# A change to a kernel

A Trainium2 kernel in Tile for eight cores. Each change is traced through the code before it is run; then its result is given, and at the end why.

## The inputs

From the reference program:

~~~python
kernel_name = 'mk_cond_seq_d2_seqx_r2_1871d7'
~~~

The reference program's inputs, by name, type and shape, before any split over the cores:

~~~text
x: bfloat16 [8, 512, 576]
cond_1152: bfloat16 [8, 576]
L0_cond_W_qkv: bfloat16 [576, 1728]
L0_cond_b_qkv: bfloat16 [1728]
L0_cond_W_proj: bfloat16 [576, 576]
L0_cond_b_proj: bfloat16 [576]
L0_cond_W_fc1: bfloat16 [576, 2304]
L0_cond_b_fc1: bfloat16 [2304]
L0_cond_W_fc2: bfloat16 [2304, 576]
L0_cond_b_fc2: bfloat16 [576]
L0_cond_W_ada: bfloat16 [576, 3456]
L0_cond_b_ada: bfloat16 [3456]
L1_cond_P: bfloat16 [576, 64]
L1_cond_W: bfloat16 [2016, 576]
L1_cond_b: bfloat16 [2016]
~~~

## The kernel

This version passes the check below. Lines that stand in the diff are not repeated here, as marked.

~~~python
import numpy as np
import concourse.bass as bass
from concourse import mybir
from concourse.libnrt import (
    PhysicalAddress,
    get_dma_mask_from_physical,
    logical_to_physical_core_id,
)
BF = mybir.dt.bfloat16
F32 = mybir.dt.float32
U32 = mybir.dt.uint32
ALU = mybir.AluOpType
ACT = mybir.ActivationFunctionType
L, C, H, D, FF, R = 512, 576, 16, 36, 2304, 64
NV = 2016
EPS = 1e-6
def input_shard_spec():
    return {
        "x": (("core_a", "core_b", "hbm"), None, None),
        "cond_1152": (("core_a", "core_b", "hbm"), None),
    }
def _kw(j):
    return 128 if j < 4 else 64
def _kb(j):
    return 128 if j < 4 else 65
def kernel(tc, ins, outs):
    nc = tc.nc
    V, S, G, T = nc.vector, nc.scalar, nc.gpsimd, nc.tensor
    x, c = ins["x"], ins["cond_1152"]
# ... lines 30 to 44 stand in the diff
        tc.sbuf_pool(name="qr", bufs=2) as qp,
        tc.psum_pool(name="pa", bufs=2) as pa,
# ... lines 47 to 154 stand in the diff
            pv = pa.tile([128, 2, 512], F32, name="pv", tag="ss")
            for n in range(2):
                for k in range(5):
                    T.matmul(pv[:, n, 0:288], lhsT=hT[0:_kb(k), k, t * 128:(t + 1) * 128],
# ... lines 159 to 241 stand in the diff
        Zs = wt([64, 64], F32, "Zs")
        V.tensor_scalar(ev[:], N2[:], 1.0 / 24, None, ALU.mult)
# ... lines 244 to 438 stand in the diff
~~~

## The check

Each version is built for the chip and then run in the instruction-level simulator with its race detector on. The run must end, and the outputs must be finite and agree with the reference within bounds. A version can fail by a data race, a semaphore race, a deadlock, NaN or inf, wrong values, a read of memory that it has not written, or a refusal by the build. The simulator fills memory that was never written with NaN and refuses most reads of bytes that still belong to an earlier tile. Tile gives a tile its slot at its first write; tiles of one tag take their slots in the order in which the code first writes them, while other ready work may be reordered; a deadlock over slots is found when the kernel is built.

## Change 1, to the kernel above

~~~diff
--- before.py
+++ after.py
@@ -30,15 +30,16 @@
     out = outs[0]
     eye = np.eye(128, dtype=np.float32)
     iu = np.triu(np.ones((64, 64), np.float32), 1)
-    consts = np.zeros((128, 128 + 64 * 4 + 64), np.float32)
+    consts = np.zeros((128, 128 + 64 * 3), np.float32)
     consts[:, :128] = eye
     consts[:64, 128:192] = iu
     consts[:64, 192:256] = iu + 0.5 * np.eye(64)
-    consts[:64, 256:320] = 1.5 * np.eye(64) - 0.0
-    consts[:64, 320:384] = iu.T
+    consts[:64, 256:320] = 1.5 * np.eye(64)
     consts_d = nc.inline_tensor(consts, "consts_f")
     offs = np.array([[64 + i * 63 - i * (i - 1) // 2 - i - 1] for i in range(64)], np.uint32)
     offs_d = nc.inline_tensor(offs, "offs_c")
+    TAGS = {"hT": "a", "x3T": "a", "WL": "g", "gT": "g", "Wqkv": "h", "W2": "h",
+            "WadaB": "i", "W1": "i", "xt": "e"}
     with (
         tc.sbuf_pool(name="w", bufs=1) as wp,
         tc.sbuf_pool(name="s2", bufs=2) as s2,
@@ -47,108 +48,148 @@
         tc.psum_pool(name="pb", bufs=1) as pb,
         tc.tile_pool(name="dr", bufs=1, space=bass.MemoryType.DRAM) as dp,
     ):
-        TAGS = {"hT": "a", "x2b": "a", "oT": "b", "x3": "b", "xT": "c", "x2p": "c", "xh": "d", "o": "d",
-                "xt": "e", "ob": "e", "sce": "f", "vj": "f", "WL": "g", "gT": "g", "Wqkv": "h", "W2": "h",
-                "WadaB": "i", "W1": "i"}
         def wt(shape, dt, name):
             return wp.tile(shape, dt, name=name, tag=TAGS.get(name, name))
         xt = wt([128, 4, C], BF, "xt")
-        scb = wt([128, C], BF, "cb")
-        con = wt([128, 384 + 64], F32, "con")
+        crow = wt([1, C], BF, "crow")
+        con = wt([128, 320], F32, "con")
         off_s = wt([64, 1], U32, "off_s")
         WadaA = wt([128, 5, 2 * C], BF, "WadaA")
         WadaB = wt([128, 5, 4 * C], BF, "WadaB")
         Wqkv = wt([128, 5, 3 * C], BF, "Wqkv")
         Wpr = wt([128, 5, C], BF, "Wpr")
-        b2r = wt([1, C], BF, "b2r")
+        b2b = wt([128, C], BF, "b2b")
         P = wt([128, 5, R], BF, "P")
         WL = wt([126, 16, C], BF, "WL")
         bL = wt([126, 16], BF, "bL")
-        def load_w(t, w, b, c0, c1, eng):
-            eng.dma_start(out=t[:, 0:4, :], in_=w[0:512, c0:c1].rearrange("(k p) c -> p k c", p=128))
-            eng.dma_start(out=t[0:64, 4, :], in_=w[512:576, c0:c1])
-            eng.dma_start(out=t[64:65, 4, :], in_=b[c0:c1].rearrange("(o c) -> o c", o=1))
+        def load_w(t, w, b, c0, c1, o, eng):
+            n = c1 - c0
+            eng.dma_start(out=t[:, 0:4, o:o + n], in_=w[0:512, c0:c1].rearrange("(k p) c -> p k c", p=128))
+            eng.dma_start(out=t[0:64, 4, o:o + n], in_=w[512:576, c0:c1])
+            eng.dma_start(out=t[64:65, 4, o:o + n], in_=b[c0:c1].rearrange("(o c) -> o c", o=1))
+        wada, bada = ins["L0_cond_W_ada"], ins["L0_cond_b_ada"]
+        wqkv, bqkv = ins["L0_cond_W_qkv"], ins["L0_cond_b_qkv"]
+        Pd = ins["L1_cond_P"]
         nc.sync.dma_start(out=xt[:], in_=x[0].rearrange("(t p) c -> p t c", p=128))
-        nc.sync.dma_start(out=scb[:], in_=c.broadcast_to([128, C]))
-        nc.sync.dma_start(out=con[:, 0:448], in_=consts_d[:, :])
-        nc.sync.dma_start(out=off_s[:], in_=offs_d[:, :])
-        load_w(WadaA, ins["L0_cond_W_ada"], ins["L0_cond_b_ada"], 0, 2 * C, nc.sync)
-        load_w(Wqkv, ins["L0_cond_W_qkv"], ins["L0_cond_b_qkv"], 0, 3 * C, nc.sync)
-        load_w(WadaB, ins["L0_cond_W_ada"], ins["L0_cond_b_ada"], 2 * C, 6 * C, nc.sync)
-        load_w(Wpr, ins["L0_cond_W_proj"], ins["L0_cond_b_proj"], 0, C, nc.sync)
-        Pd = ins["L1_cond_P"]
-        nc.sync.dma_start(out=P[:, 0:4, :], in_=Pd[0:512, :].rearrange("(k p) c -> p k c", p=128))
-        nc.sync.dma_start(out=P[0:64, 4, :], in_=Pd[512:576, :])
+        nc.sync.dma_start(out=crow[:], in_=c[:, :])
+        nc.scalar.dma_start(out=con[:], in_=consts_d[:, :])
+        nc.scalar.dma_start(out=P[:, 0:4, :], in_=Pd[0:512, :].rearrange("(k p) c -> p k c", p=128))
+        nc.scalar.dma_start(out=P[0:64, 4, :], in_=Pd[512:576, :])
+        load_w(WadaA, wada, bada, 0, 2 * C, 0, nc.sync)
+        load_w(Wqkv, wqkv, bqkv, 0, 2 * C, 0, nc.sync)
+        load_w(Wqkv, wqkv, bqkv, 2 * C, 3 * C, 2 * C, nc.sync)
+        load_w(WadaB, wada, bada, 2 * C, 6 * C, 0, nc.sync)
+        load_w(Wpr, ins["L0_cond_W_proj"], ins["L0_cond_b_proj"], 0, C, 0, nc.sync)
         nc.sync.dma_start(out=WL[:], in_=ins["L1_cond_W"].rearrange("(p t) c -> p t c", t=16))
         nc.sync.dma_start(out=bL[:], in_=ins["L1_cond_b"].rearrange("(p t) -> p t", t=16))
-        nc.sync.dma_start(out=b2r[:], in_=ins["L0_cond_b_fc2"].rearrange("(o c) -> o c", o=1))
+        nc.sync.dma_start(out=off_s[:], in_=offs_d[:, :])
+        nc.sync.dma_start(out=b2b[:], in_=ins["L0_cond_b_fc2"].rearrange("(o c) -> o c", o=1).broadcast_to([128, C]))
         idf = con[:, 0:128]
+        id64 = con[0:64, 0:64]
         mSU = con[0:64, 128:192]
         mN = con[0:64, 192:256]
         I15 = con[0:64, 256:320]
-        mSL = con[0:64, 320:384]
+        ones_b = wt([128, 128], BF, "ones_b")
+        G.memset(ones_b[:], 1.0)
+        ones_f = wt([128, 128], F32, "ones_f")
+        G.memset(ones_f[:], 1.0)
+        mhalf = wt([128, 4], F32, "mhalf")
+        G.memset(mhalf[:], -0.5)
         idb = wt([128, 128], BF, "idb")
         G.tensor_copy(idb[:], idf)
-        ones_b = wt([128, 128], BF, "ones_b")
-        G.memset(ones_b[:], 1.0)
-        sce = wt([128, C], F32, "sce")
-        scs = wt([128, C], F32, "scs")
-        scv = wt([128, C], BF, "scv")
-        S.activation(sce[:], scb[:], ACT.Exp, scale=-1.0)
+        scT = wt([128, 5], BF, "scT")
+        scF = wt([128, 5], F32, "scF")
+        sce = wt([128, 5], F32, "sce")
+        pcol = pb.tile([128, 5], F32, name="pcol", tag="qr")
+        V.memset(pcol[:, 4:5], 0.0)
+        for j in range(5):
+            T.matmul(pcol[0:_kw(j), j:j + 1], lhsT=crow[0:1, j * 128:j * 128 + _kw(j)], rhs=ones_b[0:1, 0:1], start=True, stop=True)
+        S.activation(sce[:], pcol[:], ACT.Exp, scale=-1.0)
         V.tensor_scalar(sce[:], sce[:], 1.0, None, ALU.add)
         V.reciprocal(sce[:], sce[:])
-        V.tensor_tensor(scs[:], scb[:], sce[:], ALU.mult)
-        V.tensor_copy(scv[:], scs[:])
-        scT = wt([128, 5], BF, "scT")
-        G.memset(scT[:, 4:5], 0.0)
-        G.memset(scT[64:65, 4:5], 1.0)
-        pcol = pb.tile([128, 512], F32, name="pcol", tag="qr")
-        for j in range(5):
-            T.matmul(pcol[0:_kw(j), j:j + 1], lhsT=scv[0:1, j * 128:j * 128 + _kw(j)], rhs=ones_b[0:1, 0:1], start=True, stop=True)
-        V.tensor_copy(scT[:, 0:4], pcol[:, 0:4])
-        V.tensor_copy(scT[0:64, 4:5], pcol[0:64, 4:5])
+        V.tensor_tensor(scF[:], pcol[:], sce[:], ALU.mult)
+        V.tensor_copy(scT[:], scF[:])
+        V.memset(scT[64:65, 4:5], 1.0)
+        scB = wt([128, 5, 128], BF, "scB")
+        G.tensor_copy(scB[:], scT[:, :, None].broadcast_to([128, 5, 128]))
         ada = wt([128, 6, 5], F32, "ada")
-        def ada_segs(segs):
-            for s in segs:
-                pt = pb.tile([128, 512], F32, name="pada", tag="qr")
-                for j in range(5):
-                    w = _kw(j)
-                    for k in range(5):
-                        T.matmul(pt[0:w, j:j + 1], lhsT=(WadaA if s < 2 else WadaB)[0:_kb(k), k, (s % 2 if s < 2 else s - 2) * C + j * 128:(s % 2 if s < 2 else s - 2) * C + j * 128 + w],
-                                 rhs=scT[0:_kb(k), k:k + 1], start=(k == 0), stop=(k == 4))
-                if s in (1, 4):
-                    V.tensor_scalar(ada[:, s, 0:4], pt[:, 0:4], 1.0, None, ALU.add)
-                    V.tensor_scalar(ada[0:64, s, 4:5], pt[0:64, 4:5], 1.0, None, ALU.add)
-                else:
-                    V.tensor_copy(ada[:, s, 0:4], pt[:, 0:4])
-                    V.tensor_copy(ada[0:64, s, 4:5], pt[0:64, 4:5])
-        ada_segs((0, 1))
+        def ada_col(s):
+            W_, o_ = (WadaA, s * C) if s < 2 else (WadaB, (s - 2) * C)
+            pt = pb.tile([128, 5], F32, name="pada", tag="qr")
+            for j in range(5):
+                w = _kw(j)
+                for k in range(5):
+                    T.matmul(pt[0:w, j:j + 1], lhsT=W_[0:_kb(k), k, o_ + j * 128:o_ + j * 128 + w],
+                             rhs=scT[0:_kb(k), k:k + 1], start=(k == 0), stop=(k == 4))
+            if s in (1, 4):
+                V.tensor_scalar(ada[:, s, 0:4], pt[:, 0:4], 1.0, None, ALU.add)
+                V.tensor_scalar(ada[0:64, s, 4:5], pt[0:64, 4:5], 1.0, None, ALU.add)
+            else:
+                V.tensor_copy(ada[:, s, 0:4], pt[:, 0:4])
+                V.tensor_copy(ada[0:64, s, 4:5], pt[0:64, 4:5])
+        def halves(ap):
+            return ap.rearrange("p (n c) -> p n c", n=2)
+        def ada_row(s, name):
+            g = wt([128, C], BF, name)
+            o_ = (s - 2) * C
+            pt = pa.tile([128, 2, 512], F32, name="pgr", tag="ss")
+            for n in range(2):
+                for k in range(5):
+                    T.matmul(pt[:, n, 0:288], lhsT=scB[0:_kb(k), k, :],
+                             rhs=WadaB[0:_kb(k), k, o_ + n * 288:o_ + (n + 1) * 288], start=(k == 0), stop=(k == 4))
+            S.activation(halves(g[:]), pt[:, :, 0:288], ACT.Copy)
+            return g
+        ada_col(0)
+        ada_col(1)
+        CP = 640
         hT = wt([128, 5, L], BF, "hT")
-        xT = wt([128, 5, L], BF, "xT")
-        oT = wt([128, 5, L], BF, "oT")
+        oT = wt([128, 4, 5, 128], BF, "oT")
         h2T = wt([128, 5, L], BF, "h2T")
-        for t in (hT, oT, h2T):
+        for t in (hT, h2T):
             G.memset(t[64:65, 4, :], 1.0)
+        st = wt([128, 8, 2, 6], F32, "st")
+        mv = wt([128, 8, 2], F32, "mv")
+        rs = wt([128, 8], F32, "rs")
+        def ln_rows(dst, src, t0, nt, sl):
+            for t in range(t0, t0 + nt):
+                for g in range(2):
+                    V.bn_stats(st[:, sl + t, g, :], src[:, t, g * 288:(g + 1) * 288])
+                V.bn_aggr(mv[:, sl + t, :], st[:, sl + t, :, :])
+            a, b = sl + t0, sl + t0 + nt
+            V.tensor_scalar(rs[:, a:b], mv[:, a:b, 1], EPS, None, ALU.add)
+            G.tensor_tensor(rs[:, a:b], rs[:, a:b], mhalf[:, 0:nt], ALU.pow)
+            for t in range(t0, t0 + nt):
+                V.tensor_scalar(dst[:, t, :], src[:, t, :], mv[:, sl + t, 0:1], rs[:, sl + t:sl + t + 1], ALU.subtract, ALU.mult)
+        def mod_T(dst, src, t0, nt, s_sc, s_sh):
+            for j in range(5):
+                w = _kw(j)
+                pt = pa.tile([128, L], BF, name="ptr", tag="mm")
+                for t in range(nt):
+                    T.transpose(pt[0:w, t * 128:(t + 1) * 128], src[:, t0 + t, j * 128:j * 128 + w], idb[:])
+                V.tensor_scalar(dst[0:w, j, t0 * 128:(t0 + nt) * 128], pt[0:w, 0:nt * 128],
+                                ada[0:w, s_sc, j:j + 1], ada[0:w, s_sh, j:j + 1], ALU.mult, ALU.add)
         xh = wt([128, 4, C], BF, "xh")
-        st = wt([128, 4, 2, 6], F32, "st")
-        mv = wt([128, 4, 2], F32, "mv")
-        rs = wt([128, 4], F32, "rs")
-        for t in range(4):
-            for g in range(2):
-                V.bn_stats(st[:, t, g, :], xt[:, t, g * 288:(g + 1) * 288])
-            V.bn_aggr(mv[:, t, :], st[:, t, :, :])
-        V.tensor_scalar(rs[:], mv[:, :, 1], EPS, None, ALU.add)
-        mhalf = wt([128, 4], F32, "mhalf")
-        G.memset(mhalf[:], -0.5)
-        G.tensor_tensor(rs[:], rs[:], mhalf[:], ALU.pow)
-        for t in range(4):
-            V.tensor_scalar(xh[:, t, :], xt[:, t, :], mv[:, t, 0:1], rs[:, t:t + 1], ALU.subtract, ALU.mult)
-        for j in range(5):
-            w = _kw(j)
-            pt = pa.tile([128, L], BF, name="ptr", tag="mm")
-            for t in range(4):
-                T.transpose(pt[0:w, t * 128:(t + 1) * 128], xh[:, t, j * 128:j * 128 + w], idb[:])
-            V.tensor_scalar(hT[0:w, j, :], pt[0:w, :], ada[0:w, 1, j:j + 1], ada[0:w, 0, j:j + 1], ALU.mult, ALU.add)
+        ln_rows(xh, xt, 0, 4, 0)
+        mod_T(hT, xh, 0, 4, 1, 0)
+        qkd = wt([128, 9, L], BF, "qkd")
+        qkp = [wt([128, 8, L], BF, "qp"), wt([128, 8, L], BF, "kp")]
+        done = set()
+        sent = set()
+        nd = 0
+        for m in (0, 4, 5, 1, 6, 2, 7, 3, 8):
+            pq = pa.tile([128, L], F32, name="pq", tag="mm")
+            for k in range(5):
+                T.matmul(pq[:], lhsT=Wqkv[0:_kb(k), k, m * 128:(m + 1) * 128], rhs=hT[0:_kb(k), k, :], start=(k == 0), stop=(k == 4))
+            V.tensor_copy(qkd[:, m, :], pq[:])
+            for sec in range(2):
+                for h in range(H):
+                    r0 = sec * C + 36 * h
+                    a, b = max(r0, m * 128), min(r0 + 36, (m + 1) * 128)
+                    if a < b:
+                        p = 64 * (h % 2) + a - r0
+                        eng = nc.sync if nd % 2 else nc.gpsimd
+                        nd += 1
+                        eng.dma_start(out=qkp[sec][p:p + b - a, h // 2, :], in_=qkd[a - m * 128:b - m * 128, m, :])
         va = wt([128, 4, H, 37], BF, "va")
         G.memset(va[:, :, :, 36:37], 1.0)
         for t in range(4):
@@ -159,83 +200,199 @@
                              rhs=Wqkv[0:_kb(k), k, 2 * C + n * 288:2 * C + (n + 1) * 288], start=(k == 0), stop=(k == 4))
             V.tensor_copy(va[:, t, :, 0:36].rearrange("p (n h) d -> p n h d", n=2),
                           pv[:, :, 0:288].rearrange("p n (h d) -> p n h d", d=36))
-        Wpad = wt([128, 5, 2 * H * 64], BF, "Wpad")
-        G.memset(Wpad[:], 0.0)
-        for k in range(5):
-            (G if k < 2 else V).tensor_copy(Wpad[0:_kb(k), k, :].rearrange("p (h e) -> p h e", e=64)[:, :, 0:36],
-                                            Wqkv[0:_kb(k), k, 0:2 * C].rearrange("p (h d) -> p h d", d=36))
-        o = wt([128, 4, C], BF, "o")
-        for hp in range(8):
-            qk = []
-            for w0 in (0, C):
-                pq = pa.tile([128, L], F32, name="pq", tag="mm")
-                for k in range(5):
-                    T.matmul(pq[:], lhsT=Wpad[0:_kb(k), k, (w0 // C) * 1024 + hp * 128:(w0 // C) * 1024 + (hp + 1) * 128], rhs=hT[0:_kb(k), k, :], start=(k == 0), stop=(k == 4))
-                sb = s2.tile([128, L], BF, name="qk%d" % (w0 > 0))
-                V.tensor_copy(sb[:], pq[:])
-                qk.append(sb)
-            qT, kT = qk
-            pT = s2.tile([128, 4, 2, L], BF, name="pT")
-            for kt in range(4):
-                ps = pa.tile([128, 2, 512], F32, name="ps", tag="ss")
-                for e in range(2):
-                    T.matmul(ps[:, e, :], lhsT=kT[64 * e:64 * e + 36, kt * 128:(kt + 1) * 128],
-                             rhs=qT[64 * e:64 * e + 36, :], start=True, stop=True)
-                S.activation(pT[:, kt, :, :], ps[:], ACT.Exp, scale=1.0 / 6.0)
-            po = pb.tile([128, 4, 2, 37], F32, name="po")
-            for qt in range(4):
-                for e in range(2):
-                    for kt in range(4):
-                        T.matmul(po[:, qt, e, :], lhsT=pT[:, kt, e, qt * 128:(qt + 1) * 128],
-                                 rhs=va[:, kt, 2 * hp + e, :], start=(kt == 0), stop=(kt == 3))
-            rc = s2.tile([128, 4, 2, 1], F32, name="rc")
-            V.reciprocal(rc[:], po[:, :, :, 36:37])
-            V.tensor_tensor(o[:, :, hp * 72:(hp + 1) * 72].rearrange("p t (e d) -> p t e d", e=2),
-                            po[:, :, :, 0:36], rc[:].broadcast_to([128, 4, 2, 36]), ALU.mult)
+        def sq(name, dt=F32):
+            return qp.tile([64, 64], dt, name=name)
+        def mm64(lhsT, rhs, name):
+            pt = pb.tile([64, 64], F32, name=name, tag="qr")
+            T.matmul(pt[:], lhsT=lhsT, rhs=rhs, start=True, stop=True)
+            return pt
+        def tr64(src, name):
+            pt = pb.tile([64, 64], F32, name=name, tag="qr")
+            T.transpose(pt[:], src, id64)
+            return pt
+        Pf = wt([128, 5, R], F32, "Pf")
+        G.tensor_copy(Pf[:, 0:4, :], P[:, 0:4, :])
+        G.tensor_copy(Pf[0:64, 4, :], P[0:64, 4, :])
+        PT = wt([64, C], F32, "PT")
+        pt = pa.tile([64, 1024], F32, name="ppt", tag="ss")
         for j in range(5):
             w = _kw(j)
-            pt = pa.tile([128, L], BF, name="ptr", tag="mm")
-            for t in range(4):
-                T.transpose(pt[0:w, t * 128:(t + 1) * 128], xt[:, t, j * 128:j * 128 + w], idb[:])
-            V.tensor_copy(xT[0:w, j, :], pt[0:w, :])
-        ada_segs((2, 3, 4, 5))
+            T.transpose(pt[:, j * 128:j * 128 + w], Pf[0:w, j, :], idf[0:w, 0:w])
+        S.activation(PT[:, 0:512], pt[:, 0:512], ACT.Copy)
+        S.activation(PT[:, 512:576], pt[:, 512:576], ACT.Copy)
+        pG = pb.tile([64, 64], F32, name="pG", tag="qr")
+        for j in range(5):
+            T.matmul(pG[:], lhsT=Pf[0:_kw(j), j, :], rhs=Pf[0:_kw(j), j, :], start=(j == 0), stop=(j == 4))
+        Gm = wt([64, 64], F32, "Gram")
+        V.tensor_copy(Gm[:], pG[:])
+        jk = wt([64, 64], F32, "jk")
+        dg = wt([64, 1], F32, "dg")
+        V.tensor_tensor(jk[:], Gm[:], id64, ALU.mult)
+        V.tensor_reduce(dg[:], jk[:], mybir.AxisListType.X, ALU.add)
+        G.tensor_tensor(dg[:], dg[:], mhalf[0:64, 0:1], ALU.pow)
+        Wm, Wt_ = sq("Wm"), sq("Wt")
+        V.tensor_scalar(Wm[:], id64, dg[:], None, ALU.mult)
+        V.tensor_copy(Wt_[:], Wm[:])
+        for it in range(7):
+            p1 = mm64(Gm[:], Wt_[:], "p1")
+            t1 = sq("t1")
+            V.tensor_copy(t1[:], p1[:])
+            p2 = mm64(Wt_[:], t1[:], "p2")
+            ct = sq("ct")
+            V.tensor_tensor(ct[:], p2[:], mN, ALU.mult)
+            V.tensor_tensor(ct[:], I15, ct[:], ALU.subtract)
+            pw = pb.tile([64, 2, 64], F32, name="pw", tag="qr")
+            T.matmul(pw[:, 0, :], lhsT=ct[:], rhs=Wm[:], start=True, stop=True)
+            T.matmul(pw[:, 1, :], lhsT=Wm[:], rhs=ct[:], start=True, stop=True)
+            Wb = qp.tile([64, 2, 64], F32, name="Wb")
+            V.tensor_copy(Wb[:], pw[:])
+            Wm, Wt_ = Wb[:, 0, :], Wb[:, 1, :]
+        U = wt([128, 5, R], BF, "U")
+        Q1 = wt([64, 2, 64], F32, "Q1")
+        UT = wt([64, C], BF, "UT")
+        pu = pa.tile([128, 1024], F32, name="pu", tag="ss")
+        for j in range(5):
+            w = _kw(j)
+            T.matmul(pu[0:w, j * 64:(j + 1) * 64], lhsT=PT[:, j * 128:j * 128 + w], rhs=Wt_, start=True, stop=True)
+        T.matmul(pu[0:64, 512:576], lhsT=Wt_, rhs=PT[:, 0:64], start=True, stop=True)
+        V.tensor_copy(Q1[:, 0, :], pu[0:64, 0:64])
+        V.tensor_copy(Q1[:, 1, :], pu[0:64, 512:576])
+        S.activation(U[:, 0:4, :], pu[:, 0:256].rearrange("p (k r) -> p k r", k=4), ACT.Copy)
+        S.activation(U[0:64, 4, :], pu[0:64, 256:320], ACT.Copy)
+        put = pa.tile([64, 2, 512], F32, name="put", tag="ss")
+        for n in range(2):
+            T.matmul(put[:, n, 0:288], lhsT=Wt_, rhs=PT[:, n * 288:(n + 1) * 288], start=True, stop=True)
+        S.activation(halves(UT[:]), put[:, :, 0:288], ACT.Copy)
+        VV = Q1
+        sg = None
+        NSW = 12
+        for it in range(NSW + 1):
+            jj = sq("jj")
+            d = qp.tile([64, 1], F32, name="d")
+            V.tensor_tensor(jj[:], VV[:, 0, :], id64, ALU.mult)
+            V.tensor_reduce(d[:], jj[:], mybir.AxisListType.X, ALU.add)
+            sg = qp.tile([64, 1], F32, name="sg")
+            V.tensor_scalar(sg[:], d[:], 0.0, 2.0, ALU.is_ge, ALU.mult)
+            if it == NSW:
+                V.tensor_scalar(sg[:], sg[:], -1.0, None, ALU.add)
+                break
+            u = qp.tile([64, 1], F32, name="u")
+            V.scalar_tensor_tensor(u[:], sg[:], -1.0, d[:], ALU.add, ALU.add)
+            V.reciprocal(u[:], u[:])
+            Us = sq("Us")
+            V.scalar_tensor_tensor(Us[:], VV[:, 0, :], u[:], mSU, ALU.mult, ALU.mult)
+            LT = sq("LT")
+            G.tensor_tensor(LT[:], VV[:, 1, :], mSU, ALU.mult)
+            pv2 = pb.tile([64, 2, 64], F32, name="pv2", tag="qr")
+            T.matmul(pv2[:, 0, :], lhsT=LT[:], rhs=Us[:], start=True, stop=True)
+            T.matmul(pv2[:, 1, :], lhsT=Us[:], rhs=LT[:], start=True, stop=True)
+            VV = qp.tile([64, 2, 64], F32, name="VV")
+            V.tensor_tensor(VV[:], Q1[:], pv2[:], ALU.subtract)
+        o = wt([128, 4, CP], BF, "o")
+        G.memset(o[:, :, C:CP], 1.0)
+        qT, kT = qkp
+        HQ = 256
+        def attention(hf):
+            q0 = hf * HQ
+            for hp in range(8):
+                pT = s2.tile([128, 2, 2, 2, HQ], BF, name="pT")
+                for kk in range(2):
+                    ps = pa.tile([128, 2, 2, HQ], F32, name="ps", tag="ss")
+                    for i in range(2):
+                        kt = 2 * kk + i
+                        for e in range(2):
+                            T.matmul(ps[:, e, i, :], lhsT=kT[64 * e:64 * e + 36, hp, kt * 128:(kt + 1) * 128],
+                                     rhs=qT[64 * e:64 * e + 36, hp, q0:q0 + HQ], start=True, stop=True)
+                    S.activation(pT[:, kk], ps[:], ACT.Exp, scale=1.0 / 6.0)
+                po = pb.tile([128, 2, 2, 37], F32, name="po")
+                for qt in range(2):
+                    for e in range(2):
+                        for kt in range(4):
+                            T.matmul(po[:, qt, e, :], lhsT=pT[:, kt // 2, e, kt % 2, qt * 128:(qt + 1) * 128],
+                                     rhs=va[:, kt, 2 * hp + e, :], start=(kt == 0), stop=(kt == 3))
+                rc = s2.tile([128, 2, 2, 1], F32, name="rc")
+                V.reciprocal(rc[:], po[:, :, :, 36:37])
+                V.tensor_tensor(o[:, 2 * hf:2 * hf + 2, hp * 72:(hp + 1) * 72].rearrange("p t (e d) -> p t e d", e=2),
+                                po[:, :, :, 0:36], rc[:].broadcast_to([128, 2, 2, 36]), ALU.mult)
+        attention(0)
+        attention(1)
+        ada_col(3)
+        ada_col(4)
+        ga = ada_row(2, "ga")
+        G.tensor_tensor(Wpr[:, 0:4, :], Wpr[:, 0:4, :], ga[:, None, :].broadcast_to([128, 4, C]), ALU.mult)
+        G.tensor_tensor(Wpr[0:65, 4, :], Wpr[0:65, 4, :], ga[0:65, :], ALU.mult)
+        gm = ada_row(5, "gm")
         W1 = wt([128, 5, FF], BF, "W1")
         W2 = wt([128, 18, C], BF, "W2")
-        load_w(W1, ins["L0_cond_W_fc1"], ins["L0_cond_b_fc1"], 0, FF, nc.sync)
+        load_w(W1, ins["L0_cond_W_fc1"], ins["L0_cond_b_fc1"], 0, FF, 0, nc.sync)
         nc.sync.dma_start(out=W2[:], in_=ins["L0_cond_W_fc2"].rearrange("(k p) c -> p k c", p=128))
+        G.tensor_tensor(b2b[:], b2b[:], gm[:], ALU.mult)
+        for k in range(0, 18, 6):
+            G.tensor_tensor(W2[:, k:k + 6, :], W2[:, k:k + 6, :], gm[:, None, :].broadcast_to([128, 6, C]), ALU.mult)
+        x2 = wt([128, 4, C], BF, "x2")
+        x2p = wt([128, 4, C], BF, "x2p")
+        xh2 = wt([128, 4, C], BF, "xh2")
+        def proj(t0, nt):
+            for t in range(t0, t0 + nt):
+                pt = pa.tile([128, 5, 128], BF, name="pot", tag="mm")
+                for j in range(5):
+                    T.transpose(pt[:, j, :], o[:, t, j * 128:(j + 1) * 128], idb[:])
+                S.activation(oT[:, t], pt[:], ACT.Copy)
+                pp = pa.tile([128, 2, 512], F32, name="pp", tag="ss")
+                for n in range(2):
+                    for k in range(5):
+                        T.matmul(pp[:, n, 0:288], lhsT=oT[0:_kb(k), t, k, :], rhs=Wpr[0:_kb(k), k, n * 288:(n + 1) * 288],
+                                 start=(k == 0), stop=(k == 4))
+                V.tensor_tensor(halves(x2[:, t, :]), pp[:, :, 0:288], halves(xt[:, t, :]), ALU.add)
+                G.tensor_tensor(x2p[:, t, :], x2[:, t, :], b2b[:], ALU.add)
+            ln_rows(xh2, x2, t0, nt, 4)
+            mod_T(h2T, xh2, t0, nt, 4, 3)
+        proj(0, 2)
+        proj(2, 2)
+        gT = wt([128, 18, L], BF, "gT")
+        def fc1(t0, nt):
+            a, b = t0 * 128, (t0 + nt) * 128
+            for m in range(0, 18, 2):
+                p1 = pa.tile([128, 2, HQ], F32, name="pf1", tag="mm")
+                for i in range(2):
+                    for k in range(5):
+                        T.matmul(p1[:, i, :], lhsT=W1[0:_kb(k), k, (m + i) * 128:(m + i + 1) * 128], rhs=h2T[0:_kb(k), k, a:b],
+                                 start=(k == 0), stop=(k == 4))
+                S.activation(gT[:, m:m + 2, a:b], p1[:], ACT.Gelu_apprx_tanh)
+        fc1(0, 2)
+        fc1(2, 2)
+        scd = wt([128, C], F32, "scd")
+        scs = wt([126, C], F32, "scs")
+        psc = pa.tile([128, 2, 512], F32, name="psc", tag="ss")
+        for j in range(5):
+            w = _kw(j)
+            G.tensor_scalar(scd[0:w, j * 128:j * 128 + w], idf[0:w, 0:w], scF[0:w, j:j + 1], None, ALU.mult)
+            T.matmul(psc[0:126, j // 4, (j % 4) * 128:(j % 4) * 128 + w], lhsT=ones_f[0:w, 0:126], rhs=scd[0:w, j * 128:j * 128 + w], start=True, stop=True)
+        S.activation(scs[:, 0:512], psc[0:126, 0, :], ACT.Copy)
+        S.activation(scs[:, 512:576], psc[0:126, 1, 0:64], ACT.Copy)
         v = wt([126, 16], F32, "v")
         vj = wt([126, C], F32, "vj")
         for t in range(16):
-            V.tensor_tensor(vj[:], WL[:, t, :], scs[0:126, :], ALU.mult)
-            V.tensor_reduce(v[:, t:t + 1], vj[:], mybir.AxisListType.X, ALU.add)
+            V.tensor_tensor_reduce(out=vj[:], in0=WL[:, t, :], in1=scs[:], scale=1.0, scalar=0.0, op0=ALU.mult, op1=ALU.add,
+                                   accum_out=v[:, t:t + 1])
         V.tensor_tensor(v[:], v[:], bL[:], ALU.add)
         vd = dp.tile([64 + NV + 64, 1], F32, name="vd")
         zz = wt([1, 64], F32, "zz")
-        V.memset(zz[:], 0.0)
+        G.memset(zz[:], 0.0)
         nc.sync.dma_start(out=vd[0:64, :].rearrange("n o -> o n"), in_=zz[:])
         nc.sync.dma_start(out=vd[64 + NV:, :].rearrange("n o -> o n"), in_=zz[:])
         nc.sync.dma_start(out=vd[64:64 + NV, :].rearrange("(p t) o -> p (t o)", t=16), in_=v[:])
         Au = wt([64, 64], F32, "Au")
         G.indirect_dma_start(out=Au[:], out_offset=None, in_=vd[:, :],
                              in_offset=bass.IndirectOffsetOnAxis(ap=off_s[:, 0:1], axis=0))
-        def sq(name, dt=F32):
-            return qp.tile([64, 64], dt, name=name)
-        def pq64(lhsT, rhs, name):
-            pt = pb.tile([64, 64], F32, name=name, tag="qr")
-            T.matmul(pt[:], lhsT=lhsT, rhs=rhs, start=True, stop=True)
-            return pt
-        def tr64(src, name):
-            pt = pb.tile([64, 64], F32, name=name, tag="qr")
-            T.transpose(pt[:], src, idf[0:64, 0:64])
-            return pt
         SC = 2.0 ** -10
         V.scalar_tensor_tensor(Au[:], Au[:], SC, mSU, ALU.mult, ALU.mult)
         pAT = tr64(Au[:], "pAT")
         B = wt([64, 64], F32, "B")
         V.tensor_tensor(B[:], Au[:], pAT[:], ALU.subtract)
         N = wt([64, 64], F32, "N")
-        V.tensor_copy(N[:], pq64(B[:], B[:], "pN")[:])
-        pN2 = pq64(N[:], N[:], "pN2")
+        V.tensor_copy(N[:], mm64(B[:], B[:], "pN")[:])
+        pN2 = mm64(N[:], N[:], "pN2")
         N2 = wt([64, 64], F32, "N2")
         V.tensor_copy(N2[:], pN2[:])
         ev = wt([64, 64], F32, "ev")
@@ -244,195 +401,55 @@
         V.scalar_tensor_tensor(ev[:], N[:], -0.5, ev[:], ALU.mult, ALU.add)
         V.tensor_scalar(Zs[:], N2[:], 1.0 / 120, None, ALU.mult)
         V.scalar_tensor_tensor(Zs[:], N[:], -1.0 / 6, Zs[:], ALU.mult, ALU.add)
-        V.tensor_tensor(Zs[:], Zs[:], idf[0:64, 0:64], ALU.add)
-        pod = pq64(B[:], Zs[:], "pod")
-        E = sq("E")
-        F = sq("F")
-        V.tensor_tensor(E[:], ev[:], pod[:], ALU.subtract)
-        V.tensor_tensor(F[:], ev[:], pod[:], ALU.add)
+        V.tensor_tensor(Zs[:], Zs[:], id64, ALU.add)
+        pod = mm64(B[:], Zs[:], "pod")
+        EF = qp.tile([64, 2, 64], F32, name="EF")
+        V.tensor_tensor(EF[:, 0, :], ev[:], pod[:], ALU.subtract)
+        V.tensor_tensor(EF[:, 1, :], ev[:], pod[:], ALU.add)
         for it in range(10):
             pe = pb.tile([64, 2, 64], F32, name="pe", tag="qr")
-            T.matmul(pe[:, 0, :], lhsT=F[:], rhs=E[:], start=True, stop=True)
-            T.matmul(pe[:, 1, :], lhsT=E[:], rhs=F[:], start=True, stop=True)
-            E2, F2 = sq("E"), sq("F")
-            V.scalar_tensor_tensor(E2[:], E[:], 2.0, pe[:, 0, :], ALU.mult, ALU.add)
-            V.scalar_tensor_tensor(F2[:], F[:], 2.0, pe[:, 1, :], ALU.mult, ALU.add)
-            E, F = E2, F2
-        Pf = wt([128, 5, R], F32, "Pf")
-        V.tensor_copy(Pf[:, 0:4, :], P[:, 0:4, :])
-        V.tensor_copy(Pf[0:64, 4, :], P[0:64, 4, :])
-        PT = wt([64, 5, 128], F32, "PT")
-        for j in range(5):
-            w = _kw(j)
-            pt = pb.tile([64, 128], F32, name="ppt", tag="qr")
-            T.transpose(pt[:, 0:w], Pf[0:w, j, :], idf[0:w, 0:w])
-            V.tensor_copy(PT[:, j, 0:w], pt[:, 0:w])
-        pG = pb.tile([64, 64], F32, name="pG", tag="qr")
-        for j in range(5):
-            T.matmul(pG[:], lhsT=Pf[0:_kw(j), j, :], rhs=Pf[0:_kw(j), j, :], start=(j == 0), stop=(j == 4))
-        Gm = wt([64, 64], F32, "Gram")
-        V.tensor_copy(Gm[:], pG[:])
-        jk = wt([64, 64], F32, "jk")
-        dg = wt([64, 1], F32, "dg")
-        V.tensor_tensor(jk[:], Gm[:], idf[0:64, 0:64], ALU.mult)
-        V.tensor_reduce(dg[:], jk[:], mybir.AxisListType.X, ALU.add)
-        S.activation(dg[:], dg[:], ACT.Ln)
-        S.activation(dg[:], dg[:], ACT.Exp, scale=-0.5)
-        Wm, Wt_ = sq("Wm"), sq("Wt")
-        V.tensor_scalar(Wm[:], idf[0:64, 0:64], dg[:], None, ALU.mult)
-        V.tensor_copy(Wt_[:], Wm[:])
-        for it in range(7):
-            p1 = pq64(Gm[:], Wt_[:], "p1")
-            t1 = sq("t1")
-            V.tensor_copy(t1[:], p1[:])
-            p2 = pq64(Wt_[:], t1[:], "p2")
-            ct = sq("ct")
-            V.tensor_tensor(ct[:], p2[:], mN, ALU.mult)
-            V.tensor_tensor(ct[:], I15, ct[:], ALU.subtract)
-            pw = pb.tile([64, 2, 64], F32, name="pw", tag="qr")
-            T.matmul(pw[:, 0, :], lhsT=ct[:], rhs=Wm[:], start=True, stop=True)
-            T.matmul(pw[:, 1, :], lhsT=Wm[:], rhs=ct[:], start=True, stop=True)
-            Wm, Wt_ = sq("Wm"), sq("Wt")
-            V.tensor_copy(Wm[:], pw[:, 0, :])
-            V.tensor_copy(Wt_[:], pw[:, 1, :])
-        U = wt([128, 5, R], BF, "U")
-        Q1 = wt([64, 64], F32, "Q1")
-        UT = wt([64, C], BF, "UT")
-        for j in range(5):
-            w = _kw(j)
-            pt = pb.tile([128, 64], F32, name="pu", tag="qr")
-            T.matmul(pt[0:w, :], lhsT=PT[:, j, 0:w], rhs=Wt_[:], start=True, stop=True)
-            V.tensor_copy(U[0:w, j, :], pt[0:w, :])
-            if j == 0:
-                V.tensor_copy(Q1[:], pt[0:64, :])
-            p2 = pb.tile([64, 128], F32, name="put", tag="qr")
-            T.matmul(p2[:, 0:w], lhsT=Wt_[:], rhs=PT[:, j, 0:w], start=True, stop=True)
-            V.tensor_copy(UT[:, j * 128:j * 128 + w], p2[:, 0:w])
-        Q1T = wt([64, 64], F32, "Q1T")
-        V.tensor_copy(Q1T[:], tr64(Q1[:], "pq1t")[:])
-        Vm, VmT = Q1, Q1T
-        sg = None
-        for it in range(13):
-            jj = sq("jj")
-            d = qp.tile([64, 1], F32, name="d")
-            V.tensor_tensor(jj[:], Vm[:], idf[0:64, 0:64], ALU.mult)
-            V.tensor_reduce(d[:], jj[:], mybir.AxisListType.X, ALU.add)
-            sg = qp.tile([64, 1], F32, name="sg")
-            V.tensor_scalar(sg[:], d[:], 0.0, 2.0, ALU.is_ge, ALU.mult)
-            V.tensor_scalar(sg[:], sg[:], -1.0, None, ALU.add)
-            if it == 12:
-                break
-            u = qp.tile([64, 1], F32, name="u")
-            V.tensor_tensor(u[:], d[:], sg[:], ALU.add)
-            V.reciprocal(u[:], u[:])
-            Us = sq("Us")
-            V.scalar_tensor_tensor(Us[:], Vm[:], u[:], mSU, ALU.mult, ALU.mult)
-            LT = sq("LT")
-            V.tensor_tensor(LT[:], VmT[:], mSU, ALU.mult)
-            pv2 = pb.tile([64, 2, 64], F32, name="pv2", tag="qr")
-            T.matmul(pv2[:, 0, :], lhsT=LT[:], rhs=Us[:], start=True, stop=True)
-            T.matmul(pv2[:, 1, :], lhsT=Us[:], rhs=LT[:], start=True, stop=True)
-            Vm, VmT = sq("Vm"), sq("VmT")
-            V.tensor_tensor(Vm[:], Q1[:], pv2[:, 0, :], ALU.subtract)
-            V.tensor_tensor(VmT[:], Q1T[:], pv2[:, 1, :], ALU.subtract)
+            T.matmul(pe[:, 0, :], lhsT=EF[:, 1, :], rhs=EF[:, 0, :], start=True, stop=True)
+            T.matmul(pe[:, 1, :], lhsT=EF[:, 0, :], rhs=EF[:, 1, :], start=True, stop=True)
+            E2 = qp.tile([64, 2, 64], F32, name="EF")
+            V.scalar_tensor_tensor(E2[:], EF[:], 2.0, pe[:], ALU.mult, ALU.add)
+            EF = E2
         UTs = wt([64, C], BF, "UTs")
         V.tensor_scalar(UTs[:], UT[:], sg[:], None, ALU.mult)
         Fs = wt([64, 64], BF, "Fs")
-        V.tensor_copy(Fs[:], F[:])
+        V.tensor_copy(Fs[:], EF[:, 1, :])
         Gf = wt([64, C], BF, "Gf")
         pg = pa.tile([128, 2, 512], F32, name="pg", tag="ss")
         for n in range(2):
             T.matmul(pg[0:64, n, 0:288], lhsT=Fs[:], rhs=UTs[:, n * 288:(n + 1) * 288], start=True, stop=True)
-        V.tensor_scalar(Gf[:].rearrange("p (n c) -> p n c", n=2), pg[0:64, :, 0:288], sg[:], None, ALU.mult)
-        x2b = wt([128, 5, L], BF, "x2b")
-        for j in range(5):
-            w = _kw(j)
-            pt = pa.tile([128, L], BF, name="ptr", tag="mm")
+        V.tensor_scalar(halves(Gf[:]), pg[0:64, :, 0:288], sg[:], None, ALU.mult)
+        x3 = wt([128, 4, CP], BF, "x3")
+        G.memset(x3[:, :, C:CP], 0.0)
+        ob = wt([128, 4, C], BF, "ob")
+        x3T = wt([128, 4, 5, 128], BF, "x3T")
+        zT = wt([64, 4, 128], BF, "zT")
+        for t in range(4):
+            ts = slice(t * 128, (t + 1) * 128)
+            pf = pa.tile([128, 2, 512], F32, name="pf2", tag="ss")
+            for n in range(2):
+                for k in range(18):
+                    T.matmul(pf[:, n, 0:288], lhsT=gT[:, k, ts], rhs=W2[:, k, n * 288:(n + 1) * 288], start=(k == 0), stop=(k == 17))
+            V.tensor_tensor(halves(x3[:, t, 0:C]), pf[:, :, 0:288], halves(x2p[:, t, :]), ALU.add)
+            pt = pa.tile([128, 5, 128], BF, name="px", tag="mm")
+            for j in range(5):
+                T.transpose(pt[:, j, :], x3[:, t, j * 128:(j + 1) * 128], idb[:])
+            S.activation(x3T[:, t], pt[:], ACT.Copy)
+            pz = pa.tile([64, 128], F32, name="pz", tag="mm")
+            for j in range(5):
+                T.matmul(pz[:], lhsT=U[0:_kw(j), j, :], rhs=x3T[0:_kw(j), t, j, :], start=(j == 0), stop=(j == 4))
+            V.tensor_copy(zT[:, t, :], pz[:])
+            pr = pa.tile([128, 2, 512], F32, name="pr", tag="ss")
+            for n in range(2):
+                T.matmul(pr[:, n, 0:288], lhsT=zT[:, t, :], rhs=Gf[:, n * 288:(n + 1) * 288], start=True, stop=True)
+            V.tensor_tensor(halves(ob[:, t, :]), pr[:, :, 0:288], halves(x3[:, t, 0:C]), ALU.add)
+        gath = wt([128, 4, 8, C], BF, "gath")
+        with tc.collective(replica_groups=[list(range(8))], shared_outs=[gath[:]], sems=4) as cc:
             for t in range(4):
-                T.transpose(pt[0:w, t * 128:(t + 1) * 128], o[:, t, j * 128:j * 128 + w], idb[:])
-            V.tensor_copy(oT[0:w, j, :], pt[0:w, :])
-        for j in range(5):
-            w = _kw(j)
-            pp = pa.tile([128, L], F32, name="pp", tag="mm")
-            for k in range(5):
-                T.matmul(pp[0:w, :], lhsT=Wpr[0:_kb(k), k, j * 128:j * 128 + w], rhs=oT[0:_kb(k), k, :], start=(k == 0), stop=(k == 4))
-            V.scalar_tensor_tensor(x2b[0:w, j, :], pp[0:w, :], ada[0:w, 2, j:j + 1], xT[0:w, j, :], ALU.mult, ALU.add)
-        xc = wt([128, 5, L], BF, "xc")
-        sqr = wt([128, 5, L], BF, "sqr")
-        pm = pa.tile([128, L], F32, name="pm", tag="mm")
-        for j in range(5):
-            T.matmul(pm[:], lhsT=ones_b[0:_kw(j), :], rhs=x2b[0:_kw(j), j, :], start=(j == 0), stop=(j == 4))
-        for j in range(5):
-            w = _kw(j)
-            V.scalar_tensor_tensor(xc[0:w, j, :], pm[0:w, :], -1.0 / C, x2b[0:w, j, :], ALU.mult, ALU.add)
-            V.tensor_tensor(sqr[0:w, j, :], xc[0:w, j, :], xc[0:w, j, :], ALU.mult)
-        pvv = pa.tile([128, L], F32, name="pvv", tag="mm")
-        for j in range(5):
-            T.matmul(pvv[:], lhsT=ones_b[0:_kw(j), :], rhs=sqr[0:_kw(j), j, :], start=(j == 0), stop=(j == 4))
-        rst = wt([128, L], F32, "rst")
-        rsb = wt([128, L], BF, "rsb")
-        V.tensor_scalar(rst[:], pvv[:], 1.0 / C, EPS, ALU.mult, ALU.add)
-        S.activation(rst[:], rst[:], ACT.Ln)
-        S.activation(rsb[:], rst[:], ACT.Exp, scale=-0.5)
-        for j in range(5):
-            w = _kw(j)
-            V.tensor_tensor(xc[0:w, j, :], xc[0:w, j, :], rsb[0:w, :], ALU.mult)
-            V.tensor_scalar(h2T[0:w, j, :], xc[0:w, j, :], ada[0:w, 4, j:j + 1], ada[0:w, 3, j:j + 1], ALU.mult, ALU.add)
-        pb2 = pb.tile([128, 512], F32, name="pb2", tag="qr")
-        for j in range(5):
-            T.matmul(pb2[0:_kw(j), j:j + 1], lhsT=b2r[0:1, j * 128:j * 128 + _kw(j)], rhs=ones_b[0:1, 0:1], start=True, stop=True)
-        gb = wt([128, 5], F32, "gb")
-        V.tensor_tensor(gb[:, 0:4], pb2[:, 0:4], ada[:, 5, 0:4], ALU.mult)
-        V.tensor_tensor(gb[0:64, 4:5], pb2[0:64, 4:5], ada[0:64, 5, 4:5], ALU.mult)
-        x2p = wt([128, 5, L], BF, "x2p")
-        for j in range(5):
-            w = _kw(j)
-            V.tensor_scalar(x2p[0:w, j, :], x2b[0:w, j, :], gb[0:w, j:j + 1], None, ALU.add)
-        gT = wt([128, 18, L], BF, "gT")
-        for m in range(18):
-            p1 = pa.tile([128, L], F32, name="pf1", tag="mm")
-            for k in range(5):
-                T.matmul(p1[:], lhsT=W1[0:_kb(k), k, m * 128:(m + 1) * 128], rhs=h2T[0:_kb(k), k, :], start=(k == 0), stop=(k == 4))
-            S.activation(gT[:, m, :], p1[:], ACT.Gelu_apprx_tanh)
-        x3 = wt([128, 5, L], BF, "x3")
-        for j in range(5):
-            w = _kw(j)
-            p2 = pa.tile([128, L], F32, name="pf2", tag="mm")
-            for k in range(18):
-                T.matmul(p2[0:w, :], lhsT=W2[:, k, j * 128:j * 128 + w], rhs=gT[:, k, :], start=(k == 0), stop=(k == 17))
-            V.scalar_tensor_tensor(x3[0:w, j, :], p2[0:w, :], ada[0:w, 5, j:j + 1], x2p[0:w, j, :], ALU.mult, ALU.add)
-        pz = pa.tile([64, L], F32, name="pz", tag="mm")
-        for j in range(5):
-            T.matmul(pz[:], lhsT=U[0:_kw(j), j, :], rhs=x3[0:_kw(j), j, :], start=(j == 0), stop=(j == 4))
-        zT = wt([64, L], BF, "zT")
-        V.tensor_copy(zT[:], pz[:])
-        ob = wt([128, 4, C], BF, "ob")
-        for t in range(4):
-            pf = pa.tile([128, 2, 512], F32, name="pf", tag="ss")
-            ts = slice(t * 128, (t + 1) * 128)
-            for n, js, w in ((0, (0, 1, 2), 384), (1, (3, 4), 192)):
-                T.matmul(pf[:, n, 0:w], lhsT=zT[:, ts], rhs=Gf[:, n * 384:n * 384 + w], start=True, stop=False)
-                for i, j in enumerate(js):
-                    kw = _kw(j)
-                    T.matmul(pf[:, n, i * 128:i * 128 + kw], lhsT=x3[0:kw, j, ts], rhs=idb[0:kw, 0:kw], start=False, stop=(i == len(js) - 1))
-            V.tensor_copy(ob[:, t, 0:384], pf[:, 0, 0:384])
-            V.tensor_copy(ob[:, t, 384:576], pf[:, 1, 0:192])
-        gath = dp.tile([128, 7, 4 * C], BF, name="gath")
-        with tc.collective(replica_groups=[list(range(8))], shared_outs=[gath[:]], sems=1) as cc:
-            for arm in tc.SwitchCoreId([mybir.EngineType.Pool]):
-                rank = arm.logical % 8
-                root = logical_to_physical_core_id(arm.logical - rank, arm.node_id_4, trn_type="TRN2")
-                if rank == 0:
-                    cc.wait_entry_barrier(synchronizes=[gath[:]])
-                    total = 0
-                    for r in range(1, 8):
-                        src = logical_to_physical_core_id(arm.logical + r, arm.node_id_4, trn_type="TRN2")
-                        total += bin(get_dma_mask_from_physical(src, root)).count("1")
-                    cc.wait_inc(cc.sems[0], total, acquire=[gath[:]])
-                    nc.gpsimd.dma_start(out=out[1:8].rearrange("b (t p) c -> p b t c", p=128),
-                                        in_=gath[:].rearrange("p b (t c) -> p b t c", t=4))
-                    nc.gpsimd.dma_start(out=out[0].rearrange("(t p) c -> p t c", p=128), in_=ob[:])
-                else:
-                    pa_ = PhysicalAddress.from_phys(root, node_id=arm.node_id_4)
-                    cc.remote_dma(gath[:, rank - 1, :], ob[:].rearrange("p t c -> p (t c)"), remote_sem=cc.sems[0],
-                                  pid=pa_.pnc, routing_id=pa_.rid, dma_engine_mask=get_dma_mask_from_physical(arm.pa.phys, root))
+                cc.remote_dma_broadcast_einops(gath[:, t], ob[:, t, :], remote_sem=cc.sems[t], repeat="R p f -> S p R f")
+            for t in range(4):
+                cc.wait_inc(cc.sems[t], 16, acquire=[gath[:, t]])
+                nc.sync.dma_start(out=out[:, t * 128:(t + 1) * 128, :].rearrange("b p c -> p b c"), in_=gath[:, t])
~~~

### Trace

1. Hunks in order.
 - Hunk 1: `consts` shrinks to 320 columns. `TAGS` shrinks to slots a, g, h, i, e.
 - Hunk 2, loads and ada: `crow`, `b2b`, split `load_w`, `ones_f`, `scF`, `scB`, `ada_col` and `ada_row` (pb `qr`, pa `ss`).
 - Hunk 2, layer norm and Q/K: `ln_rows`, `mod_T`, `qkd`, and `qp`/`kp` filled by SBUF-to-SBUF DMA.
 - Hunk 3: Newton and sweep iterations move earlier with paired tiles. Attention runs in two halves. `Wpr` and `W2` are scaled by gates. `x2`, `x2p`, `xh2`, `gT` and `scd`/`scs` are added. `V.tensor_tensor_reduce` replaces a multiply and a reduce.
 - Hunk 4: `EF` is paired, row-layout `x3`, `ob`, `x3T` and `zT` appear, and `gath` becomes `wt([128, 4, 8, C], BF, "gath")` with a broadcast collective on four semaphores.

2. Constants. Columns are 0:128 eye, 128:192 iu, 192:256 mN, 256:320 I15. `con` is [128, 320] and no slice passes 320. The removed `mSL` has no printed reader. Closed.

3. Condition column. Does `S.activation(sce[:], pcol[:], ...)` read unwritten PSUM? `V.memset(pcol[:, 4:5], 0.0)` covers all 128 partitions of column 4. The j=4 matmul then overwrites partitions 0-63. Columns 0-3 get 128 rows each. `start=True` clears bits, not data, as the Trainium skill's PSUM page states, so the other columns survive. `V.memset(scT[64:65, 4:5], 1.0)` follows for the bias row. Closed.

4. PSUM space. pa has `mm` (one bank) and `ss` (two banks) at bufs 2, so 6 banks. pb has `qr` and `po` at one bank each, so 2. The total is 8 of 8. `ppt` [64, 1024] F32 is 4096 bytes, two banks. In `pu`, columns 0:320 lie in bank 0 and 512:576 in bank 1. Each matmul stays in one bank, 288 columns at most for the `n` loops. It fits.

5. Q/K scatter. At m=0, sec=0, h=0: r0=0, a=0, b=36, p=0. At h=3: r0=108, a=108, b=128, p=64, giving 20 rows; at m=1 a=128, b=144, p=84, giving 16 rows. These tile 64..99. At m=4, columns 512:640, q's h=14 and h=15 end and sec 1 starts at 576. At m=8, columns 1024:1152 finish h=15 of k. Attention reads `64 * e:64 * e + 36`, all written. No unwritten byte.

6. Slot order for tag g. `WL` holds the only slot, and `gT` is first written in `fc1`, printed before the readers `in0=WL[:, t, :]`. Do those readers need `gT`? They need `scs`, hence `psc` (tag `ss`), hence `scF` and `ones_f`. `psc` follows the `pp` tiles, whose readers are the `x2` adds, and none of those need `gT`. Later `ss` tiles come after `psc`. So the `WL` reads are ready work that may run ahead, and the slot frees. Not a cycle.

7. Tags h, i, a. `W2` replaces `Wqkv` after the `pv` and `pq` matmuls. `W1` replaces `WadaB` after `ada_row(5, "gm")`. `x3T` replaces `hT`, whose last readers are also `pv` and `pq`. All those readers are printed earlier. Closed.

8. Row 64 of the projections. `G.memset(o[:, :, C:CP], 1.0)` makes transposed block 4, partitions 64-127, equal 1, so `oT[0:65, t, 4, :]` holds the bias row. `x3[:, :, C:CP]` is 0, and `pz` reads only `0:_kw(j)`. Written before read.

9. SBUF space: `gath` leaves DRAM, and `Wpad`'s 20480 bytes leave. Is there room? Bytes per partition of pool `w`, bufs 1, small tiles rounded to 32:
 - xt 4608, crow 1152, con 1280, off_s 32: 7072.
 - WadaA 11520, slot i 23040, slot h 20736 (W2), Wpr 5760: 68128.
 - b2b 1152, P 640, slot g 18432, bL 32: 88384.
 - ones_b 256, ones_f 512, mhalf 32, idb 256: 89440.
 - scT, scF, sce 96, scB 1280, ada 128: 90944.
 - hT/x3T 5120, oT 5120, h2T 5120: 106304.
 - st 384, mv 64, rs 32, xh 4608: 111392.
 - qkd 9216, qp 8192, kp 8192, va 4736: 141728.
 - Pf 1280, PT 2304, Gram, jk, dg 544: 145856.
 - U 640, Q1 512, UT 1152, o 5120, ga and gm 2304: 155584.
 - x2, x2p, xh2 13824: 169408.
 - scd 2304, scs 2304, v 64, vj 2304, zz 256: 176640.
 - Au, B, N, N2, ev, Zs 1536: 178176.
 - UTs 1152, Fs 128, Gf 1152: 180608.
 - x3 5120, ob 4608, zT 1024: 191360.
 - gath 4 * 8 * 576 * 2 = 36864: 228224.

10. The other pools. `s2`: pT 4096 and rc 32, two buffers, 8256. `qr`: seven 256-byte tiles, three 512-byte tiles and d, sg, u, near 3424, times two, 6848. The grand total is about 243300 bytes.

11. The limit. The Trainium skill's SBUF page gives 224 KiB active per partition, 229376 bytes, and about 208 KiB usable, 212992, after the descriptor scratch. The excess is about 30 KB over the usable amount and 14 KB over the whole memory. Could tags reduce it? Only slots a, g, h, i share; `wt` gives every other tile `TAGS.get(name, name)`, its own slot in one pool open throughout. Rounding is too small to matter.

12. Cross-check on the old code. There `gath` was in DRAM and more tags were shared (`ob` with `xt`, `o` with `xh`, `vj` with `sce`, `x2p` with `xT`). The same count gives about 171 KB for `w`, 20.5 KB for `s2` and 5.8 KB for `qr`, near 197600 bytes, under 212992. The count agrees with the version that passes.

13. Collective. Four sends each use their own semaphore, with `wait_inc(cc.sems[t], 16, ...)`. Whether 16 matches the broadcast's increments is not shown in the printed lines, so nothing is rested on it.

14. Weighing. The slot orders, PSUM banks and coverage close. The SBUF total does not. It is certain on every schedule and is met while the kernel is built, ahead of any run. The forecast is a refusal for lack of space.

Verdict before the run: the build refuses it (chance of passing: 8 in 100).

### Result

The version was refused by the build.

~~~text
ValueError: Not enough space for pool "w" with 222.875 kb per partition, max_allocated=0 in MemoryType.SB. There was 207.8740234375 kb per partition left
Pool allocated at kernel.py:59
~~~

## Trying a fix

Steps 9 to 11 already found this fault. The 222.875 kb for pool "w" is their 228224 bytes, against the 207.874 kb (212863 bytes) left. Pools `s2` and `qr` need 15104 more, so `TAGS` must recover 30465 bytes by pairing tiles with disjoint lives.

~~~diff
--- before.py
+++ after.py
@@ -40,5 +40,6 @@
     offs_d = nc.inline_tensor(offs, "offs_c")
     TAGS = {"hT": "a", "x3T": "a", "WL": "g", "gT": "g", "Wqkv": "h", "W2": "h",
-            "WadaB": "i", "W1": "i", "xt": "e"}
+            "WadaB": "i", "W1": "i", "xt": "e", "ob": "e", "xh": "d", "o": "d", "x3": "d",
+            "WadaA": "j", "qkd": "j", "qp": "k", "x2": "k", "kp": "l", "x2p": "l", "va": "m", "xh2": "m"}
     with (
         tc.sbuf_pool(name="w", bufs=1) as wp,
~~~

The pairs save 9216 (`qkd`), 13824 (`x2`, `x2p`, `xh2`), 9728 (`xh`, `o`, `x3`) and 4608 (`ob`), leaving `w` 190848 bytes and all SBUF pools 205952. In each new tag the earlier tile's last reader is printed before the later tile's first write, so no new slot cycle is expected. The older risk is tag `g`, whose `WL` readers follow `gT`; the collective and races also remain untested. Chance of passing: 68 in 100.

The patched version passed the check.

The run confirms that the patched pools fit and that the check accepts the new sharing, tag `g` and the four waits included; it was not run on a chip. The patch cures the fault and keeps `gath` in SBUF. It adds order: `xh2` now waits for the last `po` matmuls of `attention(1)`, the last readers of `va`. "`TAGS` must recover 30465 bytes" is too narrow: moving `gath` back to DRAM would save 36864.

## Why change 1 failed

`wt` gives each name its own slot unless `TAGS` merges names, so with `bufs=1` pool `w` is the sum of its slots, each at its largest tile. The build sets that sum against the bytes left; the rule is the message's own, and the Trainium skill's SBUF page gives nearly the same budget. Before the change the receive buffer lay in DRAM, more names shared a slot, and `w` came to 171264.

On a chip. The build refuses this version, so no program exists and nothing reaches a chip.

The trace in hindsight. The forecast was right. Steps 9 to 11 decided it, and their count for pool `w` is exact to the byte. The budget of 212992 in step 11 came from the skill page; the message gives about 212863. Step 13 left the count of 16 open, and the refusal does not reach it: a push adds 2 from each of 8 senders, which makes 16, and the patched version keeps that wait. The slot order of `WL` and `gT` in step 6 is also untouched by the refusal, and the patched version keeps both in slot `g`.

To carry over. When a change adds tiles to an SBUF pool or thins out its shared tags, add up the slots of all pools open together in bytes per partition against the roughly 208 KiB usable, counting each tag at its largest tile times its `bufs`.
